# A change to a kernel

A Trainium2 kernel in raw Bass. Each change is traced through the code before it is run; then its result is given, and at the end why.

## The inputs

From the reference program:

~~~python
kernel_name = 'mk_gnn_preln_d4_gnn_r16_e114c2'
~~~

The reference program's inputs, by name, type and shape:

~~~text
x: float32 [6250, 128]
src: int32 [100000]
dst: int32 [100000]
edge_attr_128: float32 [100000, 128]
edge_attr_3: float32 [100000, 3]
edge_weight: float32 [100000]
L0_gnn_W_self: float32 [128, 128]
L0_gnn_W_neigh: float32 [128, 128]
L0_gnn_bias: float32 [128]
L1_gnn_W1: float32 [128, 128]
L1_gnn_b1: float32 [128]
L1_gnn_W2: float32 [128, 128]
L1_gnn_b2: float32 [128]
L1_gnn_W3: float32 [128, 128]
L1_gnn_b3: float32 [128]
L2_gnn_W_agg: float32 [3, 128, 128]
L2_gnn_W_root: float32 [3, 128, 128]
L2_gnn_b: float32 [3, 128]
L3_gnn_W1: float32 [128, 128]
L3_gnn_as1: float32 [128]
L3_gnn_ad1: float32 [128]
L3_gnn_We1: float32 [3, 128]
L3_gnn_ae1: float32 [128]
L3_gnn_b1: float32 [128]
L3_gnn_g1: float32 [128]
L3_gnn_be1: float32 [128]
L3_gnn_W2: float32 [128, 128]
L3_gnn_as2: float32 [128]
L3_gnn_ad2: float32 [128]
L3_gnn_We2: float32 [3, 128]
L3_gnn_ae2: float32 [128]
L3_gnn_b2: float32 [128]
L3_gnn_g2: float32 [128]
L3_gnn_be2: float32 [128]
L3_gnn_W3: float32 [128, 128]
L3_gnn_as3: float32 [128]
L3_gnn_ad3: float32 [128]
L3_gnn_We3: float32 [3, 128]
L3_gnn_ae3: float32 [128]
L3_gnn_b3: float32 [128]
L3_gnn_g3: float32 [128]
L3_gnn_be3: float32 [128]
~~~

## The kernel

This version passes the check below. Parts that the changes do not touch are left out, as marked.

~~~python
from contextlib import ExitStack
import numpy as np
import concourse.bass as bass
from concourse import mybir
ALU = mybir.AluOpType
ACT = mybir.ActivationFunctionType
F32 = mybir.dt.float32
I32 = mybir.dt.int32
BF16 = mybir.dt.bfloat16
AX = mybir.AxisListType
P = 128
N, E, D = 6250, 100000, 128
NT = -(-N // P)
NPAD = NT * P
NLAST = N - (NT - 1) * P
CH = 7
NCH = NT // CH
CW = CH * D
ET = 784
EPAD = ET * P
HT = 8
BT = 2 * HT
ITERS = ET // BT
BE = BT * P
HE = HT * P
BODY_HALVES = 2 * ITERS
TB = 112
NB = ET // TB
ACCW = 6400
SROWS = E - (P - 1) * ET
BIGPOS = float(1 << 20)
HUGE = 1.0e30
LN2 = 0.6931471805599453
R_MAX = 5.0
DELTA = R_MAX / (D - 1)
COEFF = -0.5 / (DELTA * DELTA)
EPS = 1e-5
MAGIC = 12582912.0
K = 8
NG = ET // HT
SG = 30
FG = NG - SG
GROUP_WORDS = HT * D
SCATTER_AFTER = 8
SAGE = (0, 2, 3, 4)
GAT = (5, 6, 7)
def build(nc, a, out):
    ds = bass.ds
    with ExitStack() as ctx:
        def sb(name, shape, dt=F32):
            return ctx.enter_context(nc.sbuf_tensor(name, shape, dt))
        def sem(name):
            return ctx.enter_context(nc.semaphore(name))
        def sems(name, n):
            return [sem(f"{name}{i}") for i in range(n)]
        def dram(name, shape, dt=F32):
            return nc.dram_tensor(name, shape, dt, kind="Internal").ap()
        table = [dram("table0", (NPAD, D)), dram("table1", (NPAD, D))]
        seg_rows = dram("seg_rows", (NPAD, D))
        flats = dram("flats", (4, EPAD))
        flat_bf = dram("flat_bf", (10, EPAD), BF16)
        prod_rows = dram("prod_rows", (EPAD, D))
        first_of_tile = dram("first_of_tile", (ET,), I32)
        node_table = dram("node_table", (NPAD, 4))
        at_first = dram("at_first", (EPAD, 2))
        at_last = dram("at_last", (EPAD, 2))
        staged = dram("staged", (P, SG * GROUP_WORDS))
        al_flat = dram("al_flat", (EPAD,))
        ex_flat = dram("ex_flat", (EPAD,))
        X = sb("X", [P, NT * D])
        H = sb("H", [P, ACCW])
        G = sb("G", [P, NT * D])
        T = sb("T", [P, NT * D])
        acc = sb("acc", [P, ACCW])
        rows = sb("rows", [P, BT, D])
        onehot = sb("onehot", [P, BT, D])
        meta_buf = sb("meta_buf", [P, BT * 3])
        iota_coli = sb("iota_coli", [P, 1], I32)
        src_t = sb("src_t", [P, ET], I32)
        srchi_t = sb("srchi_t", [P, ET])
        loc_t = sb("loc_t", [P, ET])
        als_bf = sb("als_bf", [P, 3 * NT], BF16)
        ex_t = sb("ex_t", [P, ET])
        als_t = sb("als_t", [P, ET])
        same_s = sb("same_s", [P, ET])
        last_s = sb("last_s", [P, ET])
        seg0_row = sb("seg0_row", [1, ET], I32)
        vecs = sb("vecs", [P, 20 * D])
        mats = sb("mats", [P, 14 * D])
        iota_row = sb("iota_row", [P, D])
        iota_col = sb("iota_col", [P, 1])
        iota_int = sb("iota_int", [P, D], I32)
        ident = sb("ident", [P, P])
        before = sb("before", [P, P])
        ones = sb("ones", [P, P])
        ones_bf = sb("ones_bf", [3, P], BF16)
        pick_keep = sb("pick_keep", [6, P], BF16)
        pick_start = sb("pick_start", [6, P], BF16)
        rowmask = sb("rowmask", [P, 1])
        node_info = sb("node_info", [P, NT * 4])
# ... lines 101 to 114 left out
        PS = ctx.enter_context(nc.psum_tensor("PS", [P, 8 * 512], F32))
        iota_ps = PS[:, 8 * 512 - D:8 * 512]
        def bank(b, w=512):
            return PS[:, b * 512:b * 512 + w]
        X3 = X[:].rearrange("p (t f) -> p t f", f=D)
        G3 = G[:].rearrange("p (t f) -> p t f", f=D)
# ... lines 121 to 123 left out
        stage_in, stage_mid = stage[:, 0:CW], stage[:, 1024:1024 + CW]
        stage_out = rows[:].rearrange("p a b -> p (a b)")[:, 0:CW]
        macc = H[0:3, :]
        meta_t = G[:, 0:3 * ET]
        def scan_tmp(buf, i):
            return buf[:, i * ET:(i + 1) * ET]
        def vec(i):
            return vecs[:, i * D:(i + 1) * D]
        def vec_nodes(i, tiles=NT):
            return vec(i).unsqueeze(1).broadcast_to([P, tiles, D])
        def mat(i):
            return mats[:, i * D:(i + 1) * D]
        VEC = ["L0_gnn_bias", "L1_gnn_b3", "L2_0", "L2_1", "L2_2"]
        for l in (1, 2, 3):
# ... lines 138 to 141 left out
        MAT = ["ws_raw", "wn_raw", "ws", "wn", "W1", "W2", "W3", "agg0", "agg1", "agg2",
# ... lines 143 to 150 left out
        V = {n: i for i, n in enumerate(VEC)}
        M = {n: i for i, n in enumerate(MAT)}
# ... lines 153 to 158 left out
        def wide(buf, i):
            return buf[:, i * BE:(i + 1) * BE]
        rbf, lnp = wide(H, 0), wide(H, 1)
        attr = wide(G, 1)
        msg0 = wide(G, 2)
# ... lines 164 to 168 left out
        def real(i):
            return not isinstance(i, int) or 0 <= i < ITERS
        def wait(eng, semaphore, count):
            if not isinstance(count, int) or count > 0:
                eng.wait_ge(semaphore, count)
        def half(buf, h):
            return buf[:, h * BE // 2:(h + 1) * BE // 2]
        def banks(h):
            return PS[:, h * 1024:(h + 1) * 1024]
        dist_row = sb("dist_row", [3, BE], BF16)
        cut_row = sb("cut_row", [6, BE], BF16)
# ... lines 180 to 191 left out
        HALF_PI, NEGC, ASUM, VV, AMEAN, ALLSAME, NOLAST, PENALL, EPSC, TOTAL = 0, 1, 2, 5, 14, 17, 18, 19, 20, 21
        AMN, EDGE, THIRTY = 22, 25, 40
        def col(i, n=1):
            return cols[:, i:i + n]
        Gs = [scan_tmp(G, i) for i in range(8)]
        Hs = [scan_tmp(H, i) for i in range(4)]
# ... lines 198 to 221 left out
        flats_ready = sem("flats_ready")
        flats_stored = sem("flats_stored")
        blocks_loaded = sem("blocks_loaded")
        seg0_ready = sem("seg0_ready")
        seg0_stored = sem("seg0_stored")
        seg0_loaded = sem("seg0_loaded")
        loc_ready = sem("loc_ready")
        tiles_turned = sem("tiles_turned")
        tiles_copied = sem("tiles_copied")
        tiles_ready = sem("tiles_ready")
        info_turned = sem("info_turned")
        info_ready = sem("info_ready")
        info_scattered = sem("info_scattered")
        info_loaded = sem("info_loaded")
        info_cols = sem("info_cols")
        h_ready = sem("h_ready")
        h_chunks = sem("h_chunks")
        table_stored = sem("table_stored")
        p_staged = sem("p_staged")
        p_turned = sem("p_turned")
        p_copied = sem("p_copied")
        p_product = sem("p_product")
        p_done = sem("p_done")
        gathered = sems("gathered", 2)
        onehot_ready = sems("onehot_ready", 2)
        multiplied = sems("multiplied", 2)
        added = sems("added", 2)
        meta_staged = sems("meta_staged", 2)
        meta_added = sems("meta_added", 2)
        c_staged = sem("c_staged")
        c_product = sem("c_product")
        c_copied = sem("c_copied")
        c_stored = sem("c_stored")
        node_rows = sems("node_rows", NCH)
        dist_in = sems("dist_in", 2)
        cut_in_row = sems("cut_in_row", 2)
        attr_in = sems("attr_in", 2)
        dist_bc = sem("dist_bc")
        squared = sem("squared")
        rbf_ready = sem("rbf_ready")
        z_ready = sems("z_ready", 2)
        clamped = sems("clamped", 2)
        exp_done = sems("exp_done", 2)
        ln_done = sems("ln_done", 2)
        soft_ready = sems("soft_ready", 2)
        msg_ready = sem("msg_ready")
        msg_turned = sem("msg_turned")
        msgf_ready = sem("msgf_ready")
        keep_bc = sem("keep_bc")
# ... lines 271 to 275 left out
        scan_copied = sem("scan_copied")
        prod_stored = sems("prod_stored", 2)
        ln_in = sem("ln_in")
        ln_out = sem("ln_out")
# ... lines 280 to 285 left out
        attr_again = sem("attr_again")
        staged_out = sems("staged_out", 2)
        back_in = sems("back_in", 2)
        lo_in = sems("lo_in", 2)
        lo_bc = sems("lo_bc", 2)
        lo_hot = sems("lo_hot", 2)
        al_rows = sems("al_rows", 2)
        al_done = sems("al_done", 2)
        turn_out = sem("turn_out")
        turn_blk = sem("turn_blk")
# ... lines 296 to 304 left out
        exp_in = sem("exp_in")
        exp_out = sem("exp_out")
        ex_stored = sem("ex_stored")
        ex_loaded = sem("ex_loaded")
        ex_turned = sem("ex_turned")
        self_in = sem("self_in")
        self_out = sem("self_out")
        carry_in_ready = sem("carry_in_ready")
        carry_rows = sem("carry_rows")
        carry_scanned = sem("carry_scanned")
        carry_cols_out = sem("carry_cols_out")
        out_ready = sem("out_ready")
        out_stored = sem("out_stored")
        by_chunks = {1: 0, 3: NCH, 4: 2 * NCH, 5: 3 * NCH, 6: 4 * NCH, 7: 5 * NCH}
        whole_inputs = {0: 1, 2: 2}
        table_parts = np.cumsum([1, NCH, 1] + 5 * [NCH]).tolist()
        turn = {k: k - (k > 1) for k in range(K)}
        def taken(c):
            if c < 2 * SG:
                return (c // 2, True) if c % 2 else (SG + c // 2, False)
            return c, False
        step_of = {taken(c)[0]: c for c in range(NG)}
        def multiplied_by(k, c):
            return multiplied[c % 2], c // 2 + 1 + turn[k] * ITERS
        def gathered_by(k, g):
            return gathered[g % 2], (g // 2 + 1) * (16 * HT) + k * (ITERS * 16 * HT)
        def staged_by(l, g):
            return staged_out[g % 2], 16 * (g // 2 + 1 + l * SG // 2)
        def hold(eng):
            eng.nop(nofuse=True)
        def stepper(eng, own):
            count = {}
            def step(ins, s=own):
                count[s] = count.get(s, 0) + 1
                ins.then_inc(s, 1)
                eng.wait_ge(s, count[s])
            return step
        ctx.enter_context(nc.allow_non_contiguous_dma(reason="a few hundred single words at the start"))
        block = ctx.enter_context(nc.Block())
        @block.sync
        def _(sp):
            sp.wait_ge(pads_set, 1)
            sent = []
            def load(dst, src):
                sp.dma_start(dst, src).then_inc(loads, 16)
                sent.append(1)
            head_e = (P - 1) * ET
            for dst, name in ((dst_i, "dst"), (src_i, "src"), (ew, "edge_weight")):
                load(dst[0:P - 1, :], a[name][0:head_e].rearrange("(p j) -> p j", j=ET))
                load(dst[P - 1:P, 0:SROWS], a[name][head_e:E].unsqueeze(0))
# ... lines 355 to 391 left out
            def distances(i, h):
                wait(sp, dist_bc, i * 2 + h - 1)
                sp.dma_start(half(dist_row, h), flat_bf[0:3, ds(i * BE + h * HE, HE)]).then_inc(dist_in[h], 16)
            def attributes(i, h):
                wait(sp, msg_ready, i * 2 + h - 1)
                e = i * BE + h * HE
                tiles = HT if not isinstance(i, int) else min(HT, (E - e) // P)
                sp.dma_start(half(attr, h)[:, 0:tiles * D].rearrange("p (t f) -> p t f", f=D),
                             a["edge_attr_128"][ds(e, tiles * P), :].rearrange("(t p) f -> p t f", p=P))\
                    .then_inc(attr_in[h], 16)
                if tiles < HT:
                    e += tiles * P
                    sp.dma_start(half(attr, h)[0:E - e, tiles * D:(tiles + 1) * D], a["edge_attr_128"][e:E, :])\
                        .then_inc(attr_in[h], 16)
            def store_products(i, h):
                if real(i):
                    sp.wait_ge(scan_copied, i * 2 + h + 1)
                    sp.dma_start(prod_rows[ds(i * BE + h * HE, HE), :].rearrange("(t p) f -> p t f", p=P),
                                 half(scan_rows, h).rearrange("p (t f) -> p t f", f=D)).then_inc(prod_stored[h], 16)
            def product_transfers(i):
                for h in range(2):
                    attributes(i, h)
                    if real(i + 1):
                        distances(i + 1, h)
                    store_products(i - 2 + h, 1 - h)
                    wait(sp, start_bc, i * 2 + h - 1)
                    sp.dma_start(half(cut_row, h), flat_bf[3:9, ds(i * BE + h * HE, HE)]).then_inc(cut_in_row[h], 16)
            def store_chunk(k, c, rows3):
                sp.dma_start(table[k % 2][c * CH * P:(c + 1) * CH * P, :].rearrange("(t p) f -> p t f", p=P),
                             rows3[:, c * CH:(c + 1) * CH, :]).then_inc(table_stored, 16)
            for k in range(K):
# ... lines 423 to 435 left out
                    def take_back(g):
                        sp.wait_ge(*staged_by(l, g))
                        if g >= 2:
                            sp.wait_ge(*multiplied_by(k, step_of[g - 2]))
                        sp.dma_start(back[:, g % 2 * GROUP_WORDS:(g % 2 + 1) * GROUP_WORDS],
                                     staged[:, g * GROUP_WORDS:(g + 1) * GROUP_WORDS]).then_inc(back_in[g % 2], 16)
# ... lines 442 to 463 left out
                else:
                    sp.wait_ge(h_ready, whole_inputs[k])
                    sp.dma_start(table[k % 2].rearrange("(t p) f -> p t f", p=P), H3).then_inc(table_stored, 16)
                if k == 1:
                    for h in range(2):
                        distances(0, h)
                    for i in range(2):
                        product_transfers(i)
                    with sp.Fori(2, ITERS - 1) as i:
                        product_transfers(i)
                    product_transfers(ITERS - 1)
                    for m in range(BODY_HALVES - 3, BODY_HALVES):
                        store_products(m // 2, m % 2)
                    continue
                with sp.Fori(0, NCH) as i:
                    sp.wait_ge(c_copied, i + 1 + turn[k] * NCH)
                    sp.dma_start(seg_rows[ds(i * (CH * P), CH * P), :].rearrange("(t p) f -> p t f", p=P),
                                 stage_out.rearrange("p (t f) -> p t f", f=D)).then_inc(c_stored, 16)
# ... lines 482 to 488 left out
                             X3[:, c * CH:last_tile, :]).then_inc(out_stored, 16)
            sp.dma_start(out[(NT - 1) * P:N, :], X3[0:NLAST, NT - 1, :]).then_inc(out_stored, 16)
            sp.wait_ge(out_stored, 16 * (NCH + 1))
        @block.gpsimd
        def _(pool):
            step = stepper(pool, consts)
            step(pool.iota(iota_int[:], pattern=[[1, D]], base=0, channel_multiplier=0))
            step(pool.iota(iota_coli[:], pattern=[[0, 1]], base=0, channel_multiplier=1))
            step(pool.iota(ids_int[:], pattern=[[P, NT]], base=0, channel_multiplier=1))
            step(pool.iota(pos_i, pattern=[[P, ET]], base=0, channel_multiplier=1))
            step(pool.memset(ones[:], 1.0))
            step(pool.memset(ident[:], 0.0))
            step(pool.affine_select(out=ident[:], in_=ident[:], compare_op=ALU.not_equal, fill=1.0, base=0,
                                    pattern=[[-1, P]], channel_multiplier=1))
            step(pool.affine_select(out=before[:], in_=ones[:], compare_op=ALU.is_gt, fill=0.0, base=0,
                                    pattern=[[1, P]], channel_multiplier=-1))
            step(pool.affine_select(out=rowmask[:], in_=ones[:, 0:1], compare_op=ALU.is_gt, fill=0.0, base=NLAST,
                                    pattern=[[0, 1]], channel_multiplier=-1))
            def at(idx):
                return bass.IndirectOffsetOnAxis(idx, 0)
            for k in range(K):
                pool.wait_ge(table_stored, 16 * table_parts[k])
                def gathers(i, h):
                    if k == 1:
                        wait(pool, msg_ready, i * 2 + h - 1)
                    else:
                        wait(pool, multiplied[h], i + turn[k] * ITERS)
                    for j in range(h * HT, (h + 1) * HT):
                        t = i * BT + j
                        pool.indirect_dma_start(rows[:, j, :], None, table[k % 2], at(src_t[:, t:t + 1]))\
                            .then_inc(gathered[h], 16)
                def scatter_firsts(l):
                    pool.wait_ge(first_in, l + 1)
                    for t in range(NT):
                        pool.indirect_dma_start(at_first, at(firstpos[:, t:t + 1]), nd[:, 2 * t:2 * t + 2], None,
                                                bounds_check=EPAD - 1, oob_is_err=False).then_inc(first_sc, 16)
                def group(l, g):
                    if g == SCATTER_AFTER:
                        scatter_firsts(l)
                    if g < 2:
                        pool.wait_ge(multiplied[g], turn[k] * ITERS)
                    elif g < SG + 2:
                        pool.wait_ge(*staged_by(l, g - 2))
                    else:
                        pool.wait_ge(*multiplied_by(k, step_of[g - 2]))
                    for j in range(HT):
                        t = g * HT + j
                        pool.indirect_dma_start(rows[:, g % 2 * HT + j, :], None, table[k % 2], at(src_t[:, t:t + 1]))\
                            .then_inc(gathered[g % 2], 16)
                if k == 0:
                    pool.wait_ge(tiles_ready, 1)
                if k in GAT:
                    l = k - 5
                    for g in range(NG):
                        group(l, g)
# ... lines 544 to 547 left out
                if k == 0:
                    pool.wait_ge(info_ready, 1)
                    for t in range(NT):
                        pool.indirect_dma_start(node_table, at(cmap[:, t:t + 1]), node_info[:, 4 * t:4 * t + 4], None,
                                                bounds_check=NPAD - 1, oob_is_err=False).then_inc(info_scattered, 16)
                    pool.wait_ge(info_cols, 1)
                if k in GAT:
                    pool.wait_ge(last_st, 16 * (l + 1))
                    pool.wait_ge(last_fill, l + 1)
                    for t in range(NT):
                        pool.indirect_dma_start(nd[:, 2 * t:2 * t + 2], None, at_last, at(lastpos[:, t:t + 1]),
                                                bounds_check=EPAD - 1, oob_is_err=False).then_inc(last_ga, 16)
                if k == 1:
                    for h in range(2):
                        pool.wait_ge(prod_stored[h], 16 * ITERS)
                    for t in range(NT):
                        pool.indirect_dma_start(acc[:, t * D:(t + 1) * D], None, prod_rows, at(lastpos[:, t:t + 1]),
                                                bounds_check=EPAD - 1, oob_is_err=False).then_inc(node_rows[t // CH], 16)
                    continue
                for t in range(NT):
                    if t == 0 or (t + 1) % CH == 0:
                        pool.wait_ge(c_stored, 16 * min(NCH, (t + 1) // CH + 1) + turn[k] * (NCH * 16))
                    pool.indirect_dma_start(G3[:, t, :], None, seg_rows, at(cmap[:, t:t + 1])).then_inc(node_rows[t // CH], 16)
        @block.scalar
        def _(s):
# ... lines 573 to 577 left out
            def sqrt(scale, src, dst):
                nonlocal n_sqrt
                n_sqrt += 1
                s.wait_ge(var_ready, n_sqrt)
                nc.scalar.activation(dst, src, ACT.Sqrt, bias=col(EPSC), scale=scale).then_inc(std_ready, 1)
            def stage_turned(k, c):
                s.wait_ge(p_turned, c + 1 + k * NCH)
                wait(s, p_product, c + k * NCH)
                hold(s)
                nc.scalar.activation(stage_mid, PS[:, 0:CW], ACT.Copy).then_inc(p_copied, 1)
            def stage_chunks(k):
                s.wait_ge(c_product, turn[k] * NCH)
                for c in range(NCH):
                    if k == 5:
                        sqrt(1.0 / D, stat1[:, c * CH:(c + 1) * CH], stat1[:, c * CH:(c + 1) * CH])
                    s.wait_ge(h_chunks, by_chunks[k] + c + 1)
                    s.wait_ge(p_turned, c + k * NCH)
                    nc.scalar.activation(stage_in, H[:, c * CW:(c + 1) * CW], ACT.Copy).then_inc(p_staged, 1)
                    stage_turned(k, c)
            def stage_rows(k):
                s.wait_ge(h_ready, whole_inputs[k])
                with s.Fori(0, NCH) as i:
                    s.wait_ge(p_turned, i + k * NCH)
                    hold(s)
                    nc.scalar.activation(stage_in, H[:, ds(i * CW, CW)], ACT.Copy).then_inc(p_staged, 1)
                    stage_turned(k, i)
            def stage_products():
                for c in range(NCH):
                    s.wait_ge(node_rows[c], 2 * CH * 16)
                    s.wait_ge(p_turned, c + NCH)
                    nc.scalar.activation(stage_in, acc[:, c * CW:(c + 1) * CW], ACT.Copy).then_inc(p_staged, 1)
                    stage_turned(1, c)
            def stage_segments(k):
                for h in range(2):
                    s.wait_ge(added[h], (turn[k] + 1) * (ITERS * HT))
                with s.Fori(0, NCH) as i:
                    s.wait_ge(c_product, i + turn[k] * NCH)
                    hold(s)
                    nc.scalar.activation(stage_in, acc[:, ds(i * CW, CW)], ACT.Copy).then_inc(c_staged, 1)
            def product_slot(i, h):
                i0, m0 = i + 1, (i + 1) * 2 + h
                i1, h1 = (i + 1, 0) if h else (i, 1)
                m1 = i1 * 2 + h1
                if real(i0):
                    s.wait_ge(dist_bc, m0 + 1)
                    wait(s, z_ready[1], m0 - 1)
                    hold(s)
                    nc.scalar.activation(half(rbf, h), banks(h), ACT.Square, bias=col(NEGC)).then_inc(squared, 1)
                scan_copy(*((i, 0) if h else (i - 1, 1)))
                if real(i0):
                    s.wait_ge(squared, m0 + 1)
                    nc.scalar.activation(half(rbf, h), half(rbf, h), ACT.Exp, scale=COEFF).then_inc(rbf_ready, 1)
                if real(i1):
                    s.wait_ge(z_ready[1], m1 + 1)
                    s.wait_ge(soft_ready[0], m1 + 1)
                    logarithm(1, h1, m1)
                if real(i0):
                    s.wait_ge(z_ready[0], m0 + 1)
                    wait(s, soft_ready[1], m0 - 1)
                    logarithm(0, h, m0)
            def logarithm(n, h, m):
                hold(s)
                nc.scalar.activation(half(lnp, h), banks(h), ACT.Relu, bias=bias_cols[:, 2 + n:3 + n], scale=-1.0)\
                    .then_inc(clamped[n], 1)
                s.wait_ge(clamped[n], m + 1)
                nc.scalar.activation(half(lnp, h), half(lnp, h), ACT.Exp, bias=col(THIRTY), scale=-1.0)\
                    .then_inc(exp_done[n], 1)
                s.wait_ge(exp_done[n], m + 1)
                nc.scalar.activation(half(lnp, h), half(lnp, h), ACT.Ln, bias=1.0).then_inc(ln_done[n], 1)
            def scan_copy(i, h):
                if real(i):
                    s.wait_ge(scan_turned, i * 2 + h + 1)
                    wait(s, prod_stored[h], i * 16)
                    hold(s)
                    nc.scalar.activation(half(scan_rows, h), banks(2 + h), ACT.Copy).then_inc(scan_copied, 1)
            for k in range(K):
                if k in (0, 2):
# ... lines 655 to 662 left out
                if k == 0:
                    s.wait_ge(tiles_ready, 1)
                    with s.Fori(0, ITERS) as i:
                        for h in range(2):
                            s.wait_ge(multiplied[h], i + turn[0] * ITERS)
                            hold(s)
                            nc.scalar.activation(meta_buf[:, h * HT * 3:(h + 1) * HT * 3],
# ... lines 670 to 708 left out
        def _(pe):
# ... lines 710 to 715 left out
            mm(PS[:, 512:513], mat(M["W2"]), ones[:, 0:1], start=True, stop=True)
            mm(PS[:, 1024:1025], before[:], col(TOTAL), start=True, stop=True)
            mm(PS[:, 1536:1539], ones[:], col(ASUM, 3), start=True, stop=True).then_inc(pre_out, 1)
            pe.wait_ge(blocks_loaded, 64)
# ... lines 720 to 728 left out
            def chunk_product(k, i):
                pe.wait_ge(p_staged, i + 1 + k * NCH)
                wait(pe, p_copied, i + k * NCH)
                for j in range(CH):
                    last = tr(PS[:, j * D:(j + 1) * D], stage_in[:, j * D:(j + 1) * D], ident[:])
                last.then_inc(p_turned, 1)
                pe.wait_ge(p_copied, i + 1 + k * NCH)
                wait(pe, p_done, i + k * NCH)
                for j in range(CH):
                    turned_rows = stage_mid[:, j * D:(j + 1) * D]
                    last = mm(PS[:, 1024 + j * D:1024 + (j + 1) * D], turned_rows, row_matrix[k], start=True, stop=True)
                    if k in GAT:
                        o = 2048 + (i * CH + j) * 2
                        last = mm(PS[:, o:o + 2], turned_rows, gat_a[:, 2 * (k - 5):2 * (k - 4)], start=True, stop=True)
                last.then_inc(p_product, 1)
            def rows_product(k):
                if k in GAT:
                    for i in range(NCH):
                        chunk_product(k, i)
                else:
                    with pe.Fori(0, NCH) as i:
                        chunk_product(k, i)
            def segment_product(k):
                with pe.Fori(0, NCH) as i:
                    pe.wait_ge(c_staged, i + 1 + turn[k] * NCH)
                    pe.wait_ge(c_copied, i + turn[k] * NCH)
                    for j in range(CH):
                        last = mm(PS[:, 1024 + j * D:1024 + (j + 1) * D], stage_in[:, j * D:(j + 1) * D],
                                  seg_matrix[k], start=True, stop=True)
                    last.then_inc(c_product, 1)
            def edge_pass(k):
                with pe.Fori(0, ITERS) as i:
                    for h in range(2):
                        pe.wait_ge(gathered[h], (i + 1) * (16 * HT) + k * (ITERS * 16 * HT))
                        pe.wait_ge(onehot_ready[h], i + 1 + turn[k] * ITERS)
                        pe.wait_ge(added[h], i * HT + turn[k] * (ITERS * HT))
                        if k == 0:
                            pe.wait_ge(meta_staged[h], i + 1)
                            pe.wait_ge(meta_added[h], i * HT)
                        for j in range(HT):
                            o, r = h * 1024 + j * D, h * HT + j
                            last = mm(PS[:, o:o + D], rows[:, r, :], onehot[:, r, :], start=True, stop=True)
                            if k == 0:
                                last = mm(PS[0:3, 2048 + o:2048 + o + D], meta_buf[:, 3 * r:3 * r + 3],
                                          onehot[:, r, :], start=True, stop=True)
                        last.then_inc(multiplied[h], 1)
            def weighted_pass(k):
                for c in range(NG):
                    g, is_staged = taken(c)
                    h = c % 2
                    if is_staged:
                        pe.wait_ge(back_in[g % 2], 16 * (g // 2 + 1 + (k - 5) * SG // 2))
                        block = back[:, g % 2 * GROUP_WORDS:(g % 2 + 1) * GROUP_WORDS]
                    else:
                        pe.wait_ge(*gathered_by(k, g))
                        block = rows[:, g % 2 * HT:(g % 2 + 1) * HT, :].rearrange("p a b -> p (a b)")
                    pe.wait_ge(onehot_ready[h], c // 2 + 1 + turn[k] * ITERS)
                    pe.wait_ge(added[h], (c // 2) * HT + turn[k] * (ITERS * HT))
                    for j in range(HT):
                        o = h * 1024 + j * D
# ... lines 789 to 791 left out
            def filter_step(n, i, h):
                if real(i):
                    pe.wait_ge(soft_ready[0] if n else rbf_ready, i * 2 + h + 1)
                    for q in (2 * h, 2 * h + 1):
                        last = mm(bank(q), mat(M["W2" if n else "W1"]), rbf[:, q * 512:(q + 1) * 512],
                                  start=True, stop=True)
                    last.then_inc(z_ready[n], 1)
            def spread_distances(i, h):
                if real(i):
                    pe.wait_ge(dist_in[h], (i + 1) * 16)
                    wait(pe, soft_ready[1], i * 2 + h - 1)
                    for q in (2 * h, 2 * h + 1):
                        last = mm(bank(q), ones_bf[:], dist_row[:, q * 512:(q + 1) * 512], start=True, stop=True)
                    last.then_inc(dist_bc, 1)
            def turn_messages(i, h):
                if real(i):
                    pe.wait_ge(msg_ready, i * 2 + h + 1)
                    wait(pe, scan_copied, i * 2 + h - 1)
                    for j in range(h * HT, (h + 1) * HT):
                        last = tr(PS[:, 2048 + j * D:2048 + (j + 1) * D], msg0[:, j * D:(j + 1) * D], ident[:])
                    last.then_inc(msg_turned, 1)
            def spread_cutoffs(i, h, pick, after, done):
                if real(i):
                    pe.wait_ge(cut_in_row[h], (i + 1) * 16)
                    pe.wait_ge(after, i * 2 + h + 1)
                    for q in (2 * h, 2 * h + 1):
                        last = mm(bank(4 + q), pick[:], cut_row[:, q * 512:(q + 1) * 512], start=True, stop=True)
                    last.then_inc(done, 1)
            def turn_scans(i, h):
                if real(i):
                    pe.wait_ge(scanned, i * 2 + h + 1)
                    for j in range(h * HT, (h + 1) * HT):
                        last = tr(PS[:, 2048 + j * D:2048 + (j + 1) * D], prod[:, j * D:(j + 1) * D], ident[:])
                    last.then_inc(scan_turned, 1)
            def product_slot(i, h):
                filter_step(1, *((i + 1, 0) if h else (i, 1)))
                spread_cutoffs(i, h, pick_keep, msgf_ready, keep_bc)
                filter_step(0, i + 1, h)
                spread_cutoffs(i, h, pick_start, keep_ready, start_bc)
                turn_messages(*((i + 1, 0) if h else (i, 1)))
                spread_distances(*((i + 2, 0) if h else (i + 1, 1)))
                turn_scans(i, h)
            n_carry = 0
            def carries(n):
                nonlocal n_carry
                for _ in range(n):
                    n_carry += 1
                    pe.wait_ge(carry_in_ready, n_carry)
                    tr(PS[0:1, 3072:3072 + P], carry_cols[:, 0:1], ident[:])
                    tr(PS[0:1, 3072 + P:3072 + 2 * P], carry_cols[:, 1:2], ident[:]).then_inc(carry_rows, 1)
                    pe.wait_ge(carry_scanned, n_carry)
                    tr(PS[:, 3584:3585], carry_row[0:1, 3 * P:4 * P], ident[0:1, 0:1]).then_inc(carry_cols_out, 1)
            def attention(l):
                def spread(i, h):
                    pe.wait_ge(lo_in[h], (i + 1 + l * ITERS) * 16)
                    pe.wait_ge(lo_hot[h], i + l * ITERS)
                    for q in (2 * h, 2 * h + 1):
                        last = mm(bank(q), ones_bf[0:1, :], lo_row[:, q * 512:(q + 1) * 512], start=True, stop=True)
                    last.then_inc(lo_bc[h], 1)
                def candidates(i, h):
                    pe.wait_ge(lo_hot[h], i + 1 + l * ITERS)
                    pe.wait_ge(al_done[h], i + l * ITERS)
                    for j in range(HT):
                        o = (4 + h) * 512 + j * NT
                        for part in range(3):
                            last = mm(PS[:, o:o + NT], hot_bf[:, h, j, :], als_bf[:, part * NT:(part + 1) * NT],
                                      start=(part == 0), stop=(part == 2))
                    last.then_inc(al_rows[h], 1)
# ... lines 860 to 879 left out
            def statistics(l):
                for n in range(2):
                    for c in range(NCH):
                        if n == 0:
                            pe.wait_ge(sum_in, 2 * l * NCH + c + 1)
                        else:
                            pe.wait_ge(squares, l * NCH + c + 1)
                        for t in range(c * CH, (c + 1) * CH):
                            last = mm(PS[:, 0:D], ones[:], (G3 if n else H3)[:, t, :],
                                      start=(t == 0), stop=(t == NT - 1))
                    last.then_inc(sum_out, 1)
            for k in range(K):
                if k > 2:
                    pe.wait_ge(c_copied, turn[k] * NCH)
                if k != 1:
                    rows_product(k)
# ... lines 896 to 924 left out
        def _(v):
# ... lines 926 to 971 left out
            def in_parts(parts, x):
                step(copy(parts[0], x))
                step(tt(x, x, parts[0], ALU.subtract))
                step(copy(parts[1], x))
                step(tt(x, x, parts[1], ALU.subtract))
                step(copy(parts[2], x))
# ... lines 978 to 1025 left out
            def layer_input(k):
                step(reduce(stat0, X3, AX.X, ALU.add))
                step(ts(stat0, stat0, -1.0 / D, None, ALU.mult))
                step(tt(H3, X3, stat0.unsqueeze(2).broadcast_to([P, NT, D]), ALU.add))
                sq = acc[:, 0:NT * D]
                step(tt(sq, H[:, 0:NT * D], H[:, 0:NT * D], ALU.mult))
                reduce(stat1, sq.rearrange("p (t f) -> p t f", f=D), AX.X, ALU.add).then_inc(var_ready, 1)
                v.wait_ge(std_ready, vars_done(1))
                step(recip(stat1, stat1))
                step(stt(H3, H3, 0.0, stat1.unsqueeze(2).broadcast_to([P, NT, D]), ALU.max, ALU.mult), h_ready)
            def normalize(x, scratch, mean, var, h):
                tiles = [P, CH, D]
                step(reduce(mean, x, AX.X, ALU.add))
                step(ts(mean, mean, -1.0 / D, None, ALU.mult))
                step(tt(h, x, mean.unsqueeze(2).broadcast_to(tiles), ALU.add))
                step(tt(scratch, h, h, ALU.mult))
                reduce(var, scratch, AX.X, ALU.add).then_inc(var_ready, 1)
                v.wait_ge(std_ready, vars_done(1))
                step(recip(var, var))
                step(stt(h, h, 0.0, var.unsqueeze(2).broadcast_to(tiles), ALU.max, ALU.mult), h_chunks)
            def chunk_product(k, c):
                v.wait_ge(p_product, c + 1 + k * NCH)
                copy(T[:, c * CW:(c + 1) * CW], PS[:, 1024:1024 + CW]).then_inc(p_done, 1)
            n_vars = 0
            def vars_done(n):
                nonlocal n_vars
                n_vars += n
                return n_vars
            def rows_product(k):
                with v.Fori(0, NCH) as i:
                    v.wait_ge(p_product, i + 1 + k * NCH)
                    hold(v)
                    copy(T[:, ds(i * CW, CW)], PS[:, 1024:1024 + CW]).then_inc(p_done, 1)
                v.wait_ge(p_done, NCH + k * NCH)
            def zero_acc(k):
                step(memset(acc[:], 1.0 if k == 1 else 0.0))
            def make_onehot(k, i, h, loc):
                ranks = iota_ps if k > 1 else iota_row[:]
                tt(onehot[:, h * HT:(h + 1) * HT, :], ranks.unsqueeze(1).broadcast_to([P, HT, D]),
                   loc[:, ds(i * BT + h * HT, HT)].unsqueeze(2).broadcast_to([P, HT, D]), ALU.is_equal)\
                    .then_inc(onehot_ready[h], 1)
            def add_windows(i, h, sums, after, first):
                for j in range(HT):
                    for windows, dst, done, before_pass in sums:
                        at = dst[:, ds(first[j], D)]
                        if j in after:
                            v.wait_ge(*after[j])
                        if j == 0:
                            v.wait_ge(done[1 - h], (i + h) * HT + before_pass)
                        else:
                            v.wait_ge(done[h], i * HT + j + before_pass)
                        tt(at, at, windows[:, j * D:(j + 1) * D], ALU.add).then_inc(done[h], 1)
            seg_regs = [v.alloc_register(f"segment{j}") for j in range(HT)]
            def tile_segments(i, h):
                v.load(seg_regs, seg0_row[0:1, ds(i * BT + h * HT, HT)])
                return [v.snap(r, min_val=0, max_val=ACCW - D) for r in seg_regs]
            def edge_pass(k):
                def add_half(i, h):
                    first = tile_segments(i, h)
                    ready = {0: (multiplied[h], i + 1 + turn[k] * ITERS)}
                    sums = [(PS[:, h * 1024:(h + 1) * 1024], acc, added, turn[k] * ITERS * HT)]
                    if k == 0:
                        sums.append((PS[0:3, 2048 + h * 1024:2048 + (h + 1) * 1024], macc, meta_added, 0))
                    add_windows(i, h, sums, ready, first)
                for h in range(2):
                    make_onehot(k, 0, h, loc_t)
                with v.Fori(0, ITERS - 1) as i:
                    for h in range(2):
                        add_half(i, h)
                        v.wait_ge(multiplied[h], i + 1 + turn[k] * ITERS)
                        make_onehot(k, i + 1, h, loc_t)
                for h in range(2):
                    add_half(ITERS - 1, h)
            def weighted_pass(k):
                def weight(c, j):
                    t = taken(c)[0] * HT + j
                    return ts(onehot[:, c % 2 * HT + j, :], iota_ps, loc_t[:, t:t + 1], ex_t[:, t:t + 1],
                              ALU.is_equal, ALU.mult)
                for c in range(2):
                    for j in range(HT):
                        last = weight(c, j)
                    last.then_inc(onehot_ready[c], 1)
                before_pass = turn[k] * ITERS * HT
                for c in range(NG):
                    h, i = c % 2, c // 2
                    t = taken(c)[0] * HT
                    v.load(seg_regs, seg0_row[0:1, t:t + HT])
                    first = [v.snap(r, min_val=0, max_val=ACCW - D) for r in seg_regs]
                    v.wait_ge(*multiplied_by(k, c))
                    for j in range(HT):
                        if j == 0:
                            v.wait_ge(added[1 - h], (i + h) * HT + before_pass)
                        else:
                            v.wait_ge(added[h], i * HT + j + before_pass)
                        at = acc[:, ds(first[j], D)]
                        tt(at, at, PS[:, h * 1024 + j * D:h * 1024 + (j + 1) * D], ALU.add).then_inc(added[h], 1)
                        if c + 2 < NG:
                            last = weight(c + 2, j)
                    if c + 2 < NG:
                        last.then_inc(onehot_ready[h], 1)
            def messages(i, h):
                if real(i):
                    v.wait_ge(attr_in[h], (i + 1) * 16 + (16 if isinstance(i, int) and i == ITERS - 1 and h else 0))
                    v.wait_ge(gathered[h], (i + 1) * (16 * HT) + 1 * (ITERS * 16 * HT))
                    wait(v, msg_turned, i * 2 + h - 1)
                    hold(v)
                    tt(half(msg0, h), half(attr, h), rows[:, h * HT:(h + 1) * HT, :].rearrange("p a b -> p (a b)"),
                       ALU.mult).then_inc(msg_ready, 1)
            def softplus(n, i, h):
                if real(i):
                    v.wait_ge(ln_done[n], i * 2 + h + 1)
                    stt(half(filt if n else rbf, h), banks(h), bias_cols[:, n:n + 1], half(lnp, h), ALU.add, ALU.max)\
                        .then_inc(soft_ready[n], 1)
            def feature_messages(i, h):
                v.wait_ge(msg_turned, i * 2 + h + 1)
                v.wait_ge(soft_ready[1], i * 2 + h + 1)
                wait(v, scanned, i * 2 + h - 1)
                hold(v)
                stt(half(msgf, h), half(filt, h), -LN2, banks(2 + h), ALU.add, ALU.mult).then_inc(msgf_ready, 1)
            def cutoffs(i, h, out, spread, done):
                v.wait_ge(spread, i * 2 + h + 1)
                tt(half(out, h), half(msgf, h), banks(2 + h), ALU.mult).then_inc(done, 1)
            def running_products(i, h):
                v.wait_ge(start_ready, i * 2 + h + 1)
                wait(v, scanned, i * 2 + h)
                wait(v, scan_turned, i * 2 + h - 1)
                hold(v)
                e = (h * HE - 1) % BE
                scan(half(prod, h), half(keep, h), half(msgf, h), prod[:, e:e + 1], ALU.mult, ALU.add)\
                    .then_inc(scanned, 1)
            def product_slot(i, h):
                before = (i + 1, 0) if h else (i, 1)
                softplus(0, *before)
                if real(i):
                    feature_messages(i, h)
                messages(*before)
                if real(i):
                    cutoffs(i, h, keep, keep_bc, keep_ready)
                    cutoffs(i, h, msgf, start_bc, start_ready)
                softplus(1, *before)
                if real(i):
                    running_products(i, h)
            def product_pass():
                step(memset(prod, 0.0))
                for i in (-1, 0):
                    for h in range(2):
                        product_slot(i, h)
                with v.Fori(1, ITERS - 2) as i:
                    for h in range(2):
                        product_slot(i, h)
                for i in (ITERS - 2, ITERS - 1):
                    for h in range(2):
                        product_slot(i, h)
            def segments_out(k):
                with v.Fori(0, NCH) as i:
                    v.wait_ge(c_product, i + 1 + turn[k] * NCH)
                    v.wait_ge(c_stored, i * 16 + turn[k] * (NCH * 16))
                    copy(stage_out, PS[:, 1024:1024 + CW]).then_inc(c_copied, 1)
            def segment_facts():
                v.wait_ge(info_turned, 1)
                facts = PS[:, 2560:2560 + 3 * NT].rearrange("p (t c) -> p t c", c=3)
                step(copy(info3[:, :, 2:4], facts[:, :, 1:3]))
                step(copy(info3[:, :, 0], ids_int[:]))
                step(stt(info3[:, :, 1], info3[:, :, 2], 1.0, info3[:, :, 3], ALU.add, ALU.subtract))
                step(ts(stat0, info3[:, :, 3], 0.0, BIGPOS, ALU.is_equal, ALU.mult))
                step(tt(stat0, stat0, facts[:, :, 0], ALU.add))
                step(copy(cmap[:], stat0), info_ready)
            def node_facts():
                v.wait_ge(info_loaded, 16)
                step(copy(firstpos[:], info3[:, :, 1]))
                step(copy(lastpos[:], info3[:, :, 2]))
                step(ts(rcount[:], info3[:, :, 3], 1.0, None, ALU.max))
                step(recip(rcount[:], rcount[:]))
                step(copy(cmap[:], info3[:, :, 0]), info_cols)
            def chunk(buf3, c):
                return buf3[:, c * CH:(c + 1) * CH, :]
            def mean_layer(k):
                for c in range(NCH):
# ... lines 1204 to 1213 left out
                    else:
                        step(ts(chunk(H3, c), g, 0.0, None, ALU.max), h_chunks)
                    if k in (0, 4):
                        w = slice(c * CH, (c + 1) * CH)
# ... lines 1218 to 1223 left out
            def product_layer():
                step(tt(T3, T3, vec_nodes(bias_vec[1]), ALU.add))
                ts(G[:], T[:], 30.0, None, ALU.min).then_inc(ln_in, 1)
                v.wait_ge(ln_out, 1)
                step(tt(T[:], T[:], G[:], ALU.max))
                step(stt(X[:], T[:], -LN2, X[:], ALU.add, ALU.add))
            n_carry = 0
            def linked_scan(dst, d0, d1, ops, whole, start, backward=False):
# ... lines 1232 to 1248 left out
                step(copy(carry_in[:], PS[:, 3584:3585]))
                return r(dst), r(d0), r(d1), carry_in[:], *ops
            def attention(k):
                l = k - 5
# ... lines 1253 to 1264 left out
                def make_lo(i, h):
                    v.wait_ge(lo_bc[h], i + 1 + l * ITERS)
                    v.wait_ge(al_rows[h], i + l * ITERS)
                    hold(v)
                    ts(hot_bf[:, h, :, :].rearrange("p a b -> p (a b)"), PS[:, h * 1024:(h + 1) * 1024], iota_col[:],
                       None, ALU.is_equal).then_inc(lo_hot[h], 1)
                def pick(i, h):
                    at = l * ITERS + i
                    mask = Hs[h][:, 0:HT * NT].rearrange("p (t c) -> p t c", c=NT)
                    cand = PS[:, (4 + h) * 512:(4 + h) * 512 + HT * NT].rearrange("p (t c) -> p t c", c=NT)
                    v.wait_ge(al_done[h], at)
                    v.wait_ge(al_rows[h], at + 1)
                    hold(v)
                    for j in range(HT):
                        e = i * BT + (h * HT + j)
                        last = stt(mask[:, j, :], iota_row[:, 0:NT], srchi_t[:, ds(e, 1)], cand[:, j, :], ALU.is_equal,
                                   ALU.mult, accum_out=als_t[:, ds(e, 1)])
                    last.then_inc(al_done[h], 1)
# ... lines 1283 to 1401 left out
CONSTS = 9
LOADS = 12 + 20 + 11 + 9 + 2
_NAMES = ["x", "src", "dst", "edge_attr_128", "edge_attr_3", "edge_weight", "L0_gnn_W_self", "L0_gnn_W_neigh",
# ... lines 1405 to 1407 left out
def kernel(**inputs):
# ... lines 1409 to 1412 left out
    for name in _NAMES:
        x = np.ascontiguousarray(inputs[name])
        arrays[f"in_{name}"] = x
        aps[name] = nc.dram_tensor(f"in_{name}", x.shape, mybir.dt.from_np(x.dtype), kind="ExternalInput").ap()
    out = nc.dram_tensor("out_x", (N, D), F32, kind="ExternalOutput").ap()
# ... lines 1418 to 1421 left out
~~~

## The check

Each version is built for the chip and then run in the instruction-level simulator with its race detector on. The run must end, and the outputs must be finite and agree with the reference within bounds. A version can fail by a data race, a semaphore race, a deadlock, NaN or inf, wrong values, a read of memory that it has not written, or a refusal by the build. The simulator fills memory that was never written with NaN and refuses most reads of bytes that still belong to an earlier tile. The race detector takes semaphore waits and drains, with what follows from them, as order. Queue order serves between TensorE's matmuls and transposes, except in the row-tile case below; on another engine it does not order a compute instruction's write after an earlier compute instruction's read, whatever the distance. It also counts as data races, when nothing orders them, two engines on one PSUM bank and 32-partition quadrant, reads included; two matmuls from different row tiles of one tiling mode into one bank and quadrant; and two Pool instructions in which different Q7 cores both read or both write the same 16 partitions, the cores being counted from each operand's start partition. A wait on an engine's compute instruction covers its earlier compute instructions. Most reads of SBUF or PSUM bytes last written under another tensor's name are refused, padding included.

## Change 1, to the kernel above

~~~diff
--- before.py
+++ after.py
@@ -73,6 +73,7 @@
         T = sb("T", [P, NT * D])
         acc = sb("acc", [P, ACCW])
         rows = sb("rows", [P, BT, D])
+        rows_more = sb("rows_more", [P, HT, D])
         onehot = sb("onehot", [P, BT, D])
         meta_buf = sb("meta_buf", [P, BT * 3])
         iota_coli = sb("iota_coli", [P, 1], I32)
@@ -243,6 +244,7 @@
         p_product = sem("p_product")
         p_done = sem("p_done")
         gathered = sems("gathered", 2)
+        product_gathered = sems("product_gathered", 3)
         onehot_ready = sems("onehot_ready", 2)
         multiplied = sems("multiplied", 2)
         added = sems("added", 2)
@@ -326,8 +328,10 @@
         step_of = {taken(c)[0]: c for c in range(NG)}
         def multiplied_by(k, c):
             return multiplied[c % 2], c // 2 + 1 + turn[k] * ITERS
+        def product_rows(m):
+            return rows_more[:] if m % 3 == 2 else rows[:, m % 3 * HT:(m % 3 + 1) * HT, :]
         def gathered_by(k, g):
-            return gathered[g % 2], (g // 2 + 1) * (16 * HT) + k * (ITERS * 16 * HT)
+            return gathered[g % 2], (g // 2 + 1) * (16 * HT) + turn[k] * (ITERS * 16 * HT)
         def staged_by(l, g):
             return staged_out[g % 2], 16 * (g // 2 + 1 + l * SG // 2)
         def hold(eng):
@@ -510,13 +514,15 @@
                 pool.wait_ge(table_stored, 16 * table_parts[k])
                 def gathers(i, h):
                     if k == 1:
-                        wait(pool, msg_ready, i * 2 + h - 1)
+                        wait(pool, msg_ready, i * 2 + h - 2)
+                        to = product_rows(i * 2 + h)
                     else:
                         wait(pool, multiplied[h], i + turn[k] * ITERS)
-                    for j in range(h * HT, (h + 1) * HT):
-                        t = i * BT + j
-                        pool.indirect_dma_start(rows[:, j, :], None, table[k % 2], at(src_t[:, t:t + 1]))\
-                            .then_inc(gathered[h], 16)
+                        to = rows[:, h * HT:(h + 1) * HT, :]
+                    for j in range(HT):
+                        t = i * BT + h * HT + j
+                        pool.indirect_dma_start(to[:, j, :], None, table[k % 2], at(src_t[:, t:t + 1]))\
+                            .then_inc(product_gathered[(i * 2 + h) % 3] if k == 1 else gathered[h], 16)
                 def scatter_firsts(l):
                     pool.wait_ge(first_in, l + 1)
                     for t in range(NT):
@@ -759,7 +765,7 @@
             def edge_pass(k):
                 with pe.Fori(0, ITERS) as i:
                     for h in range(2):
-                        pe.wait_ge(gathered[h], (i + 1) * (16 * HT) + k * (ITERS * 16 * HT))
+                        pe.wait_ge(gathered[h], (i + 1) * (16 * HT) + turn[k] * (ITERS * 16 * HT))
                         pe.wait_ge(onehot_ready[h], i + 1 + turn[k] * ITERS)
                         pe.wait_ge(added[h], i * HT + turn[k] * (ITERS * HT))
                         if k == 0:
@@ -1123,13 +1129,13 @@
                             last = weight(c + 2, j)
                     if c + 2 < NG:
                         last.then_inc(onehot_ready[h], 1)
-            def messages(i, h):
+            def messages(i, h, m, rounds):
                 if real(i):
                     v.wait_ge(attr_in[h], (i + 1) * 16 + (16 if isinstance(i, int) and i == ITERS - 1 and h else 0))
-                    v.wait_ge(gathered[h], (i + 1) * (16 * HT) + 1 * (ITERS * 16 * HT))
+                    v.wait_ge(product_gathered[m % 3], (m // 3 + 1 + rounds) * (16 * HT))
                     wait(v, msg_turned, i * 2 + h - 1)
                     hold(v)
-                    tt(half(msg0, h), half(attr, h), rows[:, h * HT:(h + 1) * HT, :].rearrange("p a b -> p (a b)"),
+                    tt(half(msg0, h), half(attr, h), product_rows(m).rearrange("p a b -> p (a b)"),
                        ALU.mult).then_inc(msg_ready, 1)
             def softplus(n, i, h):
                 if real(i):
@@ -1153,12 +1159,12 @@
                 e = (h * HE - 1) % BE
                 scan(half(prod, h), half(keep, h), half(msgf, h), prod[:, e:e + 1], ALU.mult, ALU.add)\
                     .then_inc(scanned, 1)
-            def product_slot(i, h):
+            def product_slot(i, h, m, rounds=0):
                 before = (i + 1, 0) if h else (i, 1)
                 softplus(0, *before)
                 if real(i):
                     feature_messages(i, h)
-                messages(*before)
+                messages(*before, m + 1, rounds)
                 if real(i):
                     cutoffs(i, h, keep, keep_bc, keep_ready)
                     cutoffs(i, h, msgf, start_bc, start_ready)
@@ -1169,13 +1175,14 @@
                 step(memset(prod, 0.0))
                 for i in (-1, 0):
                     for h in range(2):
-                        product_slot(i, h)
-                with v.Fori(1, ITERS - 2) as i:
+                        product_slot(i, h, i * 2 + h)
+                with v.Fori(0, (ITERS - 4) // 3) as n:
+                    for i in range(1, 4):
+                        for h in range(2):
+                            product_slot(n * 3 + i, h, i * 2 + h, n * 2)
+                for i in range(ITERS - 3, ITERS):
                     for h in range(2):
-                        product_slot(i, h)
-                for i in (ITERS - 2, ITERS - 1):
-                    for h in range(2):
-                        product_slot(i, h)
+                        product_slot(i, h, i * 2 + h)
             def segments_out(k):
                 with v.Fori(0, NCH) as i:
                     v.wait_ge(c_product, i + 1 + turn[k] * NCH)
~~~

### Trace

1. Hunks in order.
 - `rows_more`: new SBUF tensor [128, 8, 128] F32, 4096 B per partition.
 - `product_gathered`: three new semaphores.
 - `product_rows(m)`: slot 0 is `rows[:, 0:8]`, slot 1 is `rows[:, 8:16]`, slot 2 is `rows_more`. `gathered_by` counts passes by `turn[k]` instead of `k`.
 - Pool `gathers`: for k == 1 it waits `msg_ready` at m-2, targets slot m % 3, and increments `product_gathered[m % 3]`.
 - PE `edge_pass`: the `gathered[h]` offset uses `turn[k]`.
 - Vector `messages`: takes m and rounds, waits `product_gathered[m % 3]`, reads `product_rows(m)`.
 - Vector `product_slot` and `product_pass`: m is passed on, and the loop is unrolled by three iterations.

2. Space. Constants: NT = 49, ET = 784, ITERS = 49, HT = 8, NG = 98. The printed allocations are: X, G, T 3*25088 = 75264; H and acc 51200; rows and onehot 16384; eight [.,784] tensors 25088; vecs 10240; mats 7168; dist_row and cut_row 8192; five [P,128] four-byte tensors 2560; three bf16 row tensors 768; node_info 784; als_bf 294; meta_buf 192; single columns 12. The sum is 198146 B. With `rows_more` it is 202242 B, against about 208 KiB = 212992 B, which the Trainium skill gives as the usable SBUF per partition. About 10.7 KB remains for the left-out allocations. Their total cannot be formed, so this stays an open risk and is not a finding.

3. Can `gathers` be called with a loop register, so that `m % 3` fails as a list index? The caller is in the left-out lines after `group(l, g)`. The printed body slices `src_t[:, t:t + 1]` with `t = i * BT + ...`, while places that take a loop value use `ds(...)`. It also uses the `wait` helper, which drops counts at or below 0: i = 0, h = 0 gave -1 before the change. Both point to Python integers. Nothing printed supports a failure here.

4. Pass counting on `gathered`. Every pass except k = 1 adds 49*128 = 6272 to each of the two semaphores. `turn` = {0:0, 1:1, 2:1, 3:2, 4:3, 5:4, 6:5, 7:6}.
 - k = 2, i = 0: the PE waits 128 + 6272. Only k = 0 came before (6272), so the first k = 2 group makes 6400. This matches.
 - k = 5, g = 0: the wait is 128 + 4*6272. Passes 0, 2, 3, 4 give exactly four. This matches.
 - k = 7, g = 97: (48+1)*128 + 6*6272 is seven full passes (0, 2, 3, 4, 5, 6, 7). This matches.
 Printed uses of `gathered` with an explicit pass term are `gathered_by`, `edge_pass` and `messages`, and all three were changed. Left-out sp lines may wait on gathers; they cannot be judged.

5. Pool trips for k = 1, m = 2i+h.
 - m = 0, 1, 2: counts -2, -1, 0 are skipped; targets are slots 0, 1, 2.
 - m = 3: waits `msg_ready >= 1`, slot 0. Message 0 was its reader and is complete at 1.
 - m = 50: waits 48, slot 2. Message 47 read slot 2 last, and 48 increments mean messages 0..47 are done.
 - m = 97: waits 95, slot 1. The last reader was message 94, covered by 95.
 In general the reuse needs message m-3 complete, which is count m-2. `.then_inc(msg_ready, 1)` sits on the reading `tt` itself, so it is a completion signal. The write after read is ordered, and the write after write follows, because message m-3 first waited for all eight gathers of that slot.

6. Are slots 0 and 1 free on entry to k = 1? `rows` doubles as `stage_out`, which the stores counted by `c_stored` read. In k = 0 the pool waits `c_stored` up to 7*16 before its last seg_rows gathers. Entry to k = 1 waits `table_stored` at 16*8. The first two groups had no further wait before the change and have none now. m = 2, which used to wait for message 0, now lands in `rows_more`, which nobody else touches.

7. Can early DMA increments fill a later wait? Per semaphore a round is 8 DMAs * 16 = 128. Round r+1 of slot s is issued only after message 3r+s finished, and that message waited for (r+1)*128. So only one round per semaphore is in flight, and each wait takes its complete count. Since the skill says only the full increment means the data landed, this is the needed form. No mixed increments can satisfy a wait.

8. Vector index mapping. `before` is (i,1) for h = 0 and (i+1,0) for h = 1; both have number 2i+h+1, passed as `m + 1`.
 - i = -1, h = 0: `real(-1)` is false, so nothing is issued.
 - i = -1, h = 1: m+1 = 0, slot 0, wait 128.
 - i = 0, h = 0: message 1, slot 1, 128. h = 1: message 2, `rows_more`, (2//3+1)*128 = 128.
 - Loop n = 0, i = 1, h = 0: message 3, slot 0, 256. n = 0, i = 3, h = 1: static 8, slot 2, 3*128.
 - n = 7, i = 2, h = 0: real i = 23, message 47; static 5, slot 2, (1+1+14)*128 = 16*128. True 47//3+1 = 16.
 - n = 14, i = 3, h = 1: real i = 45, message 92; static 8, slot 2, (2+1+28) = 31. True 92//3+1 = 31.
 - Tail i = 46, h = 0: message 93, slot 0, 32*128. i = 48, h = 0: message 97, slot 1, 33*128. i = 48, h = 1: (49,0) is not real.
 Slot 1 serves m = 1, 4, ..., 97, which is 33 rounds, so the last wait can be met.

9. Coverage: Fori(0, 15) gives i = 1..45 and range(46, 49) the rest. No iteration is lost or doubled. The special `attr_in` count for i == 48, h = 1 still sees an integer i, because (48,1) comes from the tail. Its 32 increments of the last half match the two DMAs sent by `attributes` (672 = 5*128 + 32 rows).

10. Are the expressions legal? `(m // 3 + 1 + rounds)` puts an integer left of a loop value; `at = l * ITERS + i` is the same form. `(n * 3 + i) * 2 + h` is affine. `to[:, j, :]` slices an AP as `X3[...]` does. Both `tt` inputs start at partition 0, have 1024 elements per partition and lie in SBUF, so they are legal and in one quadrant.

11. Could the deeper run-ahead form a cycle? The pool waits only on older messages. Message m waits on gather m, on attributes that wait for message m-2, and on the turn of message m-2. Gather m waits on message m-3. All edges point backwards. No PSUM access changed.

12. Leaving k = 1: k = 2 gathers into `rows` wait for the table stored after `h_ready`. The vector engine reaches that only after all messages, so the reads of slots 0 and 1 at m = 96, 97 are done.

13. Weighing. No fault is seen in the printed lines. The riskiest new access is the gather into slot 0 at m = 3, closed by `wait(pool, msg_ready, i * 2 + h - 2)` with three slots. What remains is the space total, the unseen caller of `gathers`, and unseen waits on `gathered`. The forecast is a pass.

Verdict before the run: it passes the check (chance of passing: 85 in 100).

### Result

The version passed the check. It also gave the right result on a Trainium2 chip.

## Why change 1 passed

A near version failed with a semaphore race:

~~~text
SemaphoreRace: DVE (I-30224) waits for semaphore $134 gathered0 >= 6400, which can be met by Pool (I-3645) (incremented it to 6288), Pool (I-3648) (incremented it to 6304), Pool (I-3651) (incremented it to 6320), Pool (I-3654) (incremented it to 6336), Pool (I-3657) (incremented it to 6352), Pool (I-3660) (incremented it to 6368), Pool (I-3663) (incremented it to 6384), Pool (I-3666) (incremented it to 6400) and also by Pool (I-3693) (incremented it to 6416), Pool (I-3696) (incremented it to 6432), Pool (I-3699) (incremented it to 6448), Pool (I-3702) (incremented it to 6464), Pool (I-3705) (incremented it to 6480), Pool (I-3708) (incremented it to 6496), Pool (I-3711) (incremented it to 651 [cut]
~~~

From that version to this one:

~~~diff
--- before.py
+++ after.py
@@ -245,4 +245,5 @@
         p_done = sem("p_done")
         gathered = sems("gathered", 2)
+        product_gathered = sems("product_gathered", 3)
         onehot_ready = sems("onehot_ready", 2)
         multiplied = sems("multiplied", 2)
@@ -331,5 +332,5 @@
             return rows_more[:] if m % 3 == 2 else rows[:, m % 3 * HT:(m % 3 + 1) * HT, :]
         def gathered_by(k, g):
-            return gathered[g % 2], (g // 2 + 1) * (16 * HT) + k * (ITERS * 16 * HT)
+            return gathered[g % 2], (g // 2 + 1) * (16 * HT) + turn[k] * (ITERS * 16 * HT)
         def staged_by(l, g):
             return staged_out[g % 2], 16 * (g // 2 + 1 + l * SG // 2)
@@ -522,5 +523,5 @@
                         t = i * BT + h * HT + j
                         pool.indirect_dma_start(to[:, j, :], None, table[k % 2], at(src_t[:, t:t + 1]))\
-                            .then_inc(gathered[h], 16)
+                            .then_inc(product_gathered[(i * 2 + h) % 3] if k == 1 else gathered[h], 16)
                 def scatter_firsts(l):
                     pool.wait_ge(first_in, l + 1)
@@ -765,5 +766,5 @@
                 with pe.Fori(0, ITERS) as i:
                     for h in range(2):
-                        pe.wait_ge(gathered[h], (i + 1) * (16 * HT) + k * (ITERS * 16 * HT))
+                        pe.wait_ge(gathered[h], (i + 1) * (16 * HT) + turn[k] * (ITERS * 16 * HT))
                         pe.wait_ge(onehot_ready[h], i + 1 + turn[k] * ITERS)
                         pe.wait_ge(added[h], i * HT + turn[k] * (ITERS * HT))
@@ -1129,8 +1130,8 @@
                     if c + 2 < NG:
                         last.then_inc(onehot_ready[h], 1)
-            def messages(i, h, m):
+            def messages(i, h, m, rounds):
                 if real(i):
                     v.wait_ge(attr_in[h], (i + 1) * 16 + (16 if isinstance(i, int) and i == ITERS - 1 and h else 0))
-                    v.wait_ge(gathered[h], (i + 1) * (16 * HT) + 1 * (ITERS * 16 * HT))
+                    v.wait_ge(product_gathered[m % 3], (m // 3 + 1 + rounds) * (16 * HT))
                     wait(v, msg_turned, i * 2 + h - 1)
                     hold(v)
@@ -1159,10 +1160,10 @@
                 scan(half(prod, h), half(keep, h), half(msgf, h), prod[:, e:e + 1], ALU.mult, ALU.add)\
                     .then_inc(scanned, 1)
-            def product_slot(i, h, m):
+            def product_slot(i, h, m, rounds=0):
                 before = (i + 1, 0) if h else (i, 1)
                 softplus(0, *before)
                 if real(i):
                     feature_messages(i, h)
-                messages(*before, m + 1)
+                messages(*before, m + 1, rounds)
                 if real(i):
                     cutoffs(i, h, keep, keep_bc, keep_ready)
@@ -1179,5 +1180,5 @@
                     for i in range(1, 4):
                         for h in range(2):
-                            product_slot(n * 3 + i, h, i * 2 + h)
+                            product_slot(n * 3 + i, h, i * 2 + h, n * 2)
                 for i in range(ITERS - 3, ITERS):
                     for h in range(2):
~~~

The easiest break was the counting of gathers once the third slot let `wait(pool, msg_ready, i * 2 + h - 2)` run one group further ahead. For m = 2 that count is 0, so the group starts before message 0 is done.

In the near version groups 0 and 2 both incremented `gathered[0]`. Message 0 waits for 128 + 6272 = 6400. The message lists eight Pool increments, 6288 to 6400, then more from 6416. The second set is likely group m = 2. A DVE wait at 6400 could thus be filled partly by group 2 while a row of group 0 was still missing. The message reports that ambiguity, and the Trainium skill's DMA page gives the rule: one semaphore per slot in flight, because intermediate counts say nothing about which data landed.

The kernel before the change was protected by `wait(pool, msg_ready, i * 2 + h - 1)`, which held group 2 until message 0 was done.

Here `product_gathered[(i * 2 + h) % 3]` gives each slot its own semaphore. Group m + 3 needs message m, which waited for the slot's full count. `turn[k]` then drops the k = 1 pass from `gathered`, and `n * 2` adds two rounds per six halves.

The trace in hindsight. The forecast was right. Step 7 decided it: one round in flight per semaphore, from the m - 2 wait and three semaphores. Step 8 closed the round counts; recounted, message 47 needs 16 rounds, message 92 needs 31 and message 97 needs 33, all as written. Step 4's pass offsets also recount.



Step 2's total of 202242 B covered printed tensors only, step 3 inferred integer arguments for `gathers`, and step 4 left unseen waits on `gathered` open. The build and the pass settle the space, the caller and those waits for the simulator; the correct chip result speaks for that run.

To carry over. When an added buffer slot lets DMAs run one group further ahead, check that no later group increments the semaphore of an earlier group's wait unless it is ordered after that wait or after the increments the wait counts, then recount every wait on the old semaphore and the per-trip round offset in the unrolled loop.
